# A change to a kernel

A Trainium2 kernel in Tile for eight cores. Each change is traced through the code before it is run; then its result is given, and at the end why.

## The inputs

From the reference program:

~~~python
kernel_name = 'mk_early_fusion_d1_tok_img768_r4_d3c0bb'
~~~

The reference program's inputs, by name, type and shape, before any split over the cores:

~~~text
x: bfloat16 [16, 3, 224, 224]
txt: bfloat16 [16, 128, 192]
L0_tok_W: bfloat16 [192, 768]
L0_tok_b: bfloat16 [192]
L0_tok_class_token: bfloat16 [192]
L0_tok_pos_emb: bfloat16 [197, 192]
L0_attn_sc_token: bfloat16 [1, 196, 192]
L0_attn_W_qkv: bfloat16 [192, 576]
L0_attn_W_proj: bfloat16 [192, 192]
L0_attn_b_proj: bfloat16 [192]
L0_ffn_gate_w: bfloat16 [8, 192]
L0_ffn_w1: bfloat16 [8, 192, 768]
L0_ffn_b1: bfloat16 [8, 768]
L0_ffn_w2: bfloat16 [8, 768, 192]
L0_ffn_b2: bfloat16 [8, 192]
~~~

## The kernel

This version passes the check below.

~~~python
from contextlib import ExitStack
import concourse.bass as bass
from concourse import mybir
from concourse.masks import make_identity, make_upper_triangular
BF = mybir.dt.bfloat16
F32 = mybir.dt.float32
I32 = mybir.dt.int32
AF = mybir.ActivationFunctionType
OP = mybir.AluOpType
AX = mybir.AxisListType
D, H, DH, E, HID = 192, 12, 16, 8, 768
NT = (99, 98, 128)
OFF = (226, 0, 98)
NQ, NK = 325, 521
QT = ((0, 128), (128, 128), (256, 69))
KT = ((0, 128), (128, 128), (256, 128), (384, 128), (512, 9))
def input_shard_spec():
    return {
        "x": (("core_a", "core_b", "hbm"), None, None, None),
        "txt": (("core_a", "core_b", "hbm"), None, None),
    }
def kernel(tc, ins, outs):
    nc = tc.nc
    out = outs[0][:]
    ins = {n: v[:] for n, v in ins.items()}
    with tc.sbuf_pool(name="const", bufs=1) as cp:
        k = load_inputs(tc, nc, ins, cp)
        mine = cp.tile([128, 6, D], BF, name="mine")
        good = fast(tc, nc, k, mine, cp)
        n_good = nc.values_load(good, min_val=0, max_val=128)
        with tc.If(n_good < 128):
            slow(tc, nc, k, mine)
        every = cp.tile([128, 8, 6 * D], BF, name="every")
        with tc.collective(replica_groups=[list(range(8))], shared_outs=[every[:]], sems=1) as cc:
            (recv,) = cc.sems
            cc.remote_dma_broadcast_einops(every[:], mine[:].rearrange("p a d -> p (a d)"), remote_sem=recv,
                                           repeat="R p f -> S p R f")
            cc.wait_inc(recv, 16, acquire=[every[:]])
        ov = out.rearrange("(r s) n d -> n r s d", s=2)
        ev = every[:].rearrange("p r (s t d) -> p r s t d", s=2, t=3)
        for s in range(2):
            nc.sync.dma_start(out=ov[1:99, :, s, :], in_=ev[0:98, :, s, 0, :])
            nc.scalar.dma_start(out=ov[0:1, :, s, :], in_=ev[98:99, :, s, 0, :])
            nc.scalar.dma_start(out=ov[99:197, :, s, :], in_=ev[0:98, :, s, 1, :])
            nc.sync.dma_start(out=ov[197:325, :, s, :], in_=ev[0:128, :, s, 2, :])
class K:
    pass
def row(v):
    return v.rearrange("(o d) -> o d", o=1)
def load_inputs(tc, nc, ins, cp):
    k = K()
    k.ins = ins
    x = ins["x"]
    k.x = [cp.tile([96, 14, 224], BF, name="x_sb%d" % b) for b in range(2)]
    def load_x(b, hh, eng):
        for c in range(3):
            src = x[b, c].rearrange("(g q) w -> q g w", q=16)
            eng.dma_start(out=k.x[b][32 * c + hh:32 * c + 32:2, :, 0:216], in_=src[:, :, 8 * hh:8 * hh + 216])
    k.w = cp.tile([96, 2, 768], BF, name="w_sb")
    nc.scalar.dma_start(out=k.w[:], in_=ins["L0_tok_W"].rearrange("(a p) f -> p a f", p=96))
    load_x(0, 0, nc.sync)
    load_x(0, 1, nc.scalar)
    k.txt = cp.tile([128, 2, D], BF, name="txt")
    nc.sync.dma_start(out=k.txt[:], in_=ins["txt"].rearrange("b n d -> n b d"))
    k.ident = cp.tile([128, 128], BF, name="ident")
    make_identity(nc, k.ident[:])
    k.pos = cp.tile([128, 2, D], BF, name="pos")
    pe = ins["L0_tok_pos_emb"]
    nc.gpsimd.dma_start(out=k.pos[0:98, 0, :], in_=pe[1:99, :])
    nc.gpsimd.dma_start(out=k.pos[98:99, 0, :], in_=pe[0:1, :])
    nc.gpsimd.dma_start(out=k.pos[0:98, 1, :], in_=pe[99:197, :])
    k.sc = cp.tile([98, 2, D], BF, name="sc")
    nc.scalar.dma_start(out=k.sc[:], in_=ins["L0_attn_sc_token"][0].rearrange("(a p) d -> p a d", p=98))
    wq = ins["L0_attn_W_qkv"].rearrange("(a p) f -> p a f", p=96)
    k.wqk = cp.tile([96, 2, 4, 128], BF, name="wqk")
    nc.vector.memset(k.wqk[:, :, :, 96:128], 0.0)
    k.wv = cp.tile([96, 2, D], BF, name="wv")
    for a in range(2):
        nc.sync.dma_start(out=k.wqk[:, a, :, 0:96], in_=wq[:, a, 0:2 * D].rearrange("p (i f) -> p i f", f=96))
    nc.sync.dma_start(out=k.wv[:], in_=wq[:, :, 2 * D:3 * D])
    k.bmov = cp.tile([96, D], BF, name="bmov")
    nc.vector.memset(k.bmov[:], 0.0)
    nc.scalar.dma_start(out=k.bmov[0:1, :], in_=row(ins["L0_tok_b"]))
    nc.scalar.dma_start(out=k.bmov[1:2, :], in_=row(ins["L0_tok_class_token"]))
    k.gw = cp.tile([8, D], BF, name="gw")
    nc.scalar.dma_start(out=k.gw[:], in_=ins["L0_ffn_gate_w"])
    load_x(1, 0, nc.sync)
    load_x(1, 1, nc.sync)
    k.wp = cp.tile([97, 2, D], BF, name="wp")
    nc.sync.dma_start(out=k.wp[0:96, :, :], in_=ins["L0_attn_W_proj"].rearrange("(a p) f -> p a f", p=96))
    nc.sync.dma_start(out=k.wp[96:97, 1, :], in_=row(ins["L0_attn_b_proj"]))
    k.w1 = cp.tile([97, E, 2, HID], BF, name="w1")
    k.w2 = cp.tile([128, E, 6, D], BF, name="w2")
    k.b2 = cp.tile([128, D], BF, name="b2")
    nc.vector.memset(k.b2[:], 0.0)
    nc.sync.dma_start(out=k.b2[0:8, :], in_=ins["L0_ffn_b2"])
    nc.sync.dma_start(out=k.w1[96:97, :, 1, :], in_=ins["L0_ffn_b1"].flatten().rearrange("(o e f) -> o e f", o=1, e=E))
    for e in range(0, E, 4):
        nc.sync.dma_start(out=k.w1[0:96, e:e + 4, :, :],
                          in_=ins["L0_ffn_w1"][e:e + 4].rearrange("e (a p) f -> p e a f", p=96))
        nc.sync.dma_start(out=k.w2[:, e:e + 4, :, :],
                          in_=ins["L0_ffn_w2"][e:e + 4].rearrange("e (a p) f -> p e a f", p=128))
    return k
def constants(tc, nc, k, cp):
    k.bst = cp.tile([96, 99], BF, name="bst")
    nc.vector.memset(k.bst[:], 0.0)
    nc.vector.memset(k.bst[0:2, 98:99], 1.0)
    nc.vector.memset(k.bst[0:1, 0:98], 1.0)
    nc.vector.memset(k.bst[0:1, 98:99], 0.0)
    k.hm = cp.tile([128, 6], F32, name="hm")
    nc.vector.reduce_sum(k.hm[:], k.ident[:, 0:96].rearrange("p (j d) -> p j d", d=16), axis=AX.X)
    k.bm = cp.tile([108, H], F32, name="bm")
    nc.vector.reduce_sum(k.bm[:], k.ident[0:108, 0:108].rearrange("p (j d) -> p j d", d=9), axis=AX.X)
    k.h0 = cp.tile([128, 6, D], F32, name="h0")
    k.h1 = cp.tile([128, 6, D], F32, name="h1")
    k.tri = cp.tile([128, 128], BF, name="tri")
    k.ones = cp.tile([128, 128], BF, name="ones")
    k.iota = cp.tile([128, 128], BF, name="iota")
    k.io = cp.tile([128, 128], F32, name="io")
    k.rec = cp.tile([128, 2, 2, 3, 6], F32, name="rec")
    k.pm = cp.tile([128, 2, 3, E], F32, name="pm")
def late_constants(nc, k, mine):
    make_upper_triangular(nc, k.tri[:])
    nc.gpsimd.memset(k.ones[:], 1.0)
    nc.gpsimd.iota(k.io[:], pattern=[[1, 128]], base=1, channel_multiplier=0, allow_small_or_imprecise_dtypes=True)
    nc.gpsimd.tensor_copy(k.iota[:], k.io[:])
    nc.gpsimd.memset(k.rec[:], 1.0)
    nc.gpsimd.memset(k.pm[:], 0.0)
    nc.gpsimd.memset(mine[:], 0.0)
def fast(tc, nc, k, mine, cp):
    nc.scalar.preload_act_table_set("natural_log_exp_and_others")
    constants(tc, nc, k, cp)
    with tc.sbuf_pool(name="f_one", bufs=1) as p1, tc.sbuf_pool(name="f_two", bufs=2) as p2, \
            tc.sbuf_pool(name="f_many", bufs=4) as pn, \
            tc.psum_pool(name="f_big", bufs=2) as pb, tc.psum_pool(name="f_acc", bufs=1) as pa, \
            tc.psum_pool(name="f_m", bufs=3) as pm, ExitStack() as ctx:
        f = K()
        f.p1, f.p2, f.pn, f.pb, f.pa, f.pm = p1, p2, pn, pb, pa, pm
        ctx.enter_context(tc.manual_schedule(engines={mybir.EngineType.PE, mybir.EngineType.Activation}))
        buffers(nc, f)
        weights_T(nc, k, f, cp)
        for s in range(2):
            nc.gpsimd.tensor_copy(k.h0[:, s * 3 + 2, :], k.txt[:, s, :])
        for _ in embed(nc, k, f, 0):
            pass
        shared_T(nc, k, f)
        pre = qkv(nc, k, f, 0)
        next(pre)
        shared_keys(nc, k, f)
        for _ in pre:
            pass
        late_constants(nc, k, mine)
        late_buffers(nc, f)
        side = Side()
        for s, i in attention(nc, k, f):
            if (s, i) == (0, 1):
                side.start(embed(nc, k, f, 1), qkv(nc, k, f, 1))
            elif (s, i) == (0, 21):
                side.drain()
            elif (s, i) == (1, 1):
                side.start(post(nc, k, f, 0))
            side.step()
        side.drain()
        side.start(post(nc, k, f, 1))
        for _ in experts(nc, k, f, 0, mine):
            side.step()
        side.drain()
        for _ in experts(nc, k, f, 1, mine):
            pass
        ok = p1.tile([128, 72 + 48], F32, name="ok")
        o1 = p1.tile([128, 72], F32, name="o1")
        rec = k.rec[:].rearrange("p a b c d -> p (a b c d)")
        nc.vector.tensor_scalar(o1[:], rec, 1e-30, None, OP.is_ge)
        nc.vector.scalar_tensor_tensor(ok[:, 0:72], rec, 1e20, o1[:], OP.is_le, OP.mult)
        nc.vector.tensor_scalar(ok[:, 72:120], k.pm[:].rearrange("p a b c -> p (a b c)"), 128.5, None, OP.is_le)
        okp = p1.tile([128, 1], F32, name="okp")
        nc.vector.tensor_reduce(okp[:], ok[:], axis=AX.X, op=OP.min)
        okb = p1.tile([128, 1], BF, name="okb")
        nc.vector.tensor_copy(okb[:], okp[:])
        pg = pm.tile([128, 512], F32, name="m")
        nc.tensor.matmul(pg[:, 0:1], k.ones[:], okb[:], start=True, stop=True)
        good = cp.tile([1, 1], I32, name="good")
        nc.vector.tensor_copy(good[:], pg[0:1, 0:1])
    return good[:]
class Side:
    def __init__(self):
        self.stages, self.wait = [], 0
    def start(self, *stages):
        self.stages, self.wait = list(stages), 0
    def step(self):
        while self.stages and self.wait <= 0:
            self.wait = next(self.stages[0], None)
            if self.wait is None:
                self.stages.pop(0)
                self.wait = 0
        self.wait -= 1
    def drain(self):
        for st in self.stages:
            for _ in st:
                pass
        self.stages = []
def buffers(nc, f):
    p1 = f.p1
    f.kT = [p1.tile([128, 2, NK + 7], BF, name="kT%d" % s) for s in range(2)]
    f.qm = [p1.tile([128, H, NQ + 3], BF, name="qm%d" % s) for s in range(2)]
    f.q = [p1.tile([128, 2, NQ + 3], BF, name="q%d" % s) for s in range(2)]
    f.va = [p1.tile([128, 3, H, 17], BF, name="va%d" % s) for s in range(2)]
    f.oT = [p1.tile([97, 2, NQ], BF, name="oT%d" % s) for s in range(2)]
    f.xn2 = [p1.tile([128, 3, D + 2], BF, name="xn2%d" % s) for s in range(2)]
    f.g = [p1.tile([128, 3, 128], BF, name="g%d" % s) for s in range(2)]
    f.lg = [p1.tile([128, 3, E], F32, name="lg%d" % s) for s in range(2)]
    f.o = [p1.tile([128, 3, D], BF, name="o%d" % s) for s in range(2)]
    f.kl = p1.tile([128, 2, H, 9], BF, name="kl")
    f.vs = p1.tile([128, H, 17], BF, name="vs")
    nc.vector.memset(f.vs[:, :, 16:17], 1.0)
    nc.vector.memset(f.kl[:], 0.0)
    for s in range(2):
        nc.vector.memset(f.va[s][:, :, :, 16:17], 1.0)
def late_buffers(nc, f):
    for s in range(2):
        nc.gpsimd.memset(f.oT[s][96:97, 1, :], 1.0)
        nc.gpsimd.memset(f.xn2[s][:, :, D:D + 2], 1.0)
        nc.gpsimd.memset(f.g[s][:], 0.0)
        nc.gpsimd.memset(f.lg[s][:], 0.0)
def weights_T(nc, k, f, cp):
    k.wT = cp.tile([96, 8, D], BF, name="wT")
    k.gwT = cp.tile([96, 2, 8], BF, name="gwT")
    k.scT = cp.tile([96, 2, 196], BF, name="scT")
    wv = k.w[:].rearrange("e a (q j) -> e a q j", j=8)
    for j2 in range(2):
        m = f.pm.tile([128, 512], F32, name="m")
        pt = m[:].bitcast(BF)
        for jj in range(4):
            for a in range(2):
                nc.tensor.transpose(pt[0:96, jj * D + a * 96:jj * D + (a + 1) * 96], wv[:, a, :, j2 * 4 + jj], k.ident[0:96, 0:96])
        nc.vector.tensor_copy(k.wT[:, 4 * j2:4 * j2 + 4, :].rearrange("p j d -> p (j d)"), pt[0:96, 0:4 * D])
def shared_T(nc, k, f):
    m = f.pm.tile([128, 512], F32, name="m")
    pc = m[:].bitcast(BF)
    for a in range(2):
        for i in range(2):
            nc.tensor.transpose(pc[0:96, a * 196 + i * 98:a * 196 + (i + 1) * 98], k.sc[:, i, a * 96:(a + 1) * 96], k.ident[0:98, 0:98])
        nc.tensor.transpose(pc[0:96, 400 + a * 8:408 + a * 8], k.gw[:, a * 96:(a + 1) * 96], k.ident[0:8, 0:8])
    nc.vector.tensor_copy(k.scT[:].rearrange("p a d -> p (a d)"), pc[0:96, 0:392])
    nc.vector.tensor_copy(k.gwT[:].rearrange("p a d -> p (a d)"), pc[0:96, 400:416])
def shared_keys(nc, k, f):
    f.vl = f.p1.tile([108, H, 17], BF, name="vl")
    xrep = f.p1.tile([96, 2, H, 9], BF, name="xrep")
    for a in range(2):
        nc.gpsimd.tensor_copy(xrep[:, a, :, :], k.scT[:, a:a + 1, 187:196].broadcast_to([96, H, 9]))
    for c in range(2):
        m = f.pm.tile([128, 512], F32, name="m")
        for a in range(2):
            nc.tensor.matmul(m[:, 0:196], k.wqk[:, a, 2 + c, :], k.scT[:, a, :], start=a == 0, stop=a == 1)
        nc.vector.tensor_copy(f.kT[0][:, c, NQ:NK], m[:, 0:196])
        nc.gpsimd.tensor_copy(f.kT[1][:, c, NQ:NK], f.kT[0][:, c, NQ:NK])
        nc.vector.tensor_mul(f.kl[:, c, 6 * c:6 * c + 6, :], f.kT[0][:, c:c + 1, 512:NK].broadcast_to([128, 6, 9]),
                             k.hm[:].unsqueeze(2).broadcast_to([128, 6, 9]))
    m = f.pm.tile([128, 512], F32, name="m")
    for a in range(2):
        nc.tensor.matmul(m[:, 0:D], k.scT[:, a, 59:187], k.wv[:, a, :], start=a == 0, stop=a == 1)
    nc.vector.tensor_copy(f.vs[:, :, 0:16], m[:, 0:D].rearrange("p (h d) -> p h d", d=16))
    m = f.pm.tile([128, 512], F32, name="m")
    for a in range(2):
        nc.tensor.matmul(m[0:108, 0:D], xrep[:, a, :, :].rearrange("p h j -> p (h j)"), k.wv[:, a, :],
                         start=a == 0, stop=a == 1)
    nc.vector.tensor_mul(f.vl[:, :, 0:16], m[0:108, 0:D].rearrange("p (h d) -> p h d", d=16),
                         k.bm[:].unsqueeze(2).broadcast_to([108, H, 16]))
    nc.vector.tensor_copy(f.vl[:, :, 16:17], k.bm[:].unsqueeze(2))
def embed(nc, k, f, s):
    xv = k.x[s][:].rearrange("p g (w j) -> p (g w) j", j=16)
    for t in range(2):
        m = f.pm.tile([128, 512], F32, name="m")
        n = NT[t]
        nc.tensor.matmul(m[0:n, 0:D], k.bst[:, 0:n], k.bmov[:], start=True, stop=False)
        for j in range(8):
            nc.tensor.matmul(m[0:98, 0:D], xv[:, t * 98:(t + 1) * 98, j], k.wT[:, j, :], start=False, stop=j == 7)
        nc.vector.tensor_add(k.h0[0:n, s * 3 + t, :], m[0:n, 0:D], k.pos[0:n, t, :])
        yield 1
def transposed(nc, k, f, src, dst):
    for a in range(2):
        m = f.pm.tile([128, 512], F32, name="m")
        pt = m[:].bitcast(BF)
        for t in range(3):
            n = NT[t]
            nc.tensor.transpose(pt[0:96, OFF[t]:OFF[t] + n], src[0:n, t, a * 96:(a + 1) * 96], k.ident[0:n, 0:n])
        nc.vector.tensor_copy(dst[0:96, a, 0:NQ], pt[0:96, 0:NQ])
def qkv(nc, k, f, s):
    xn = f.p2.tile([128, 3, D], BF, name="xn")
    layernorm(nc, f.p2, k.h0, s, xn, act=s == 0)
    xT = f.p2.tile([96, 2, 384], BF, name="xT")
    nc.gpsimd.tensor_copy(xT[:, :, NQ:384], k.scT[:, :, 0:59])
    yield 5
    transposed(nc, k, f, xn, xT)
    yield 2
    for c in range(2):
        m = f.pm.tile([128, 512], F32, name="m")
        for a in range(2):
            nc.tensor.matmul(m[:, 0:NQ], k.wqk[:, a, c, :], xT[:, a, 0:NQ], start=a == 0, stop=a == 1)
        if s == 0:
            nc.scalar.copy(f.q[s][:, c, 0:NQ], m[:, 0:NQ])
        else:
            nc.vector.tensor_copy(f.q[s][:, c, 0:NQ], m[:, 0:NQ])
        yield 1
        m = f.pm.tile([128, 512], F32, name="m")
        for a in range(2):
            nc.tensor.matmul(m[:, 0:NQ], k.wqk[:, a, 2 + c, :], xT[:, a, 0:NQ], start=a == 0, stop=a == 1)
        nc.vector.tensor_copy(f.kT[s][:, c, 0:NQ], m[:, 0:NQ])
        for j in range(6):
            nc.vector.tensor_scalar_mul(f.qm[s][:, 6 * c + j, 0:NQ], f.q[s][:, c, 0:NQ], k.hm[:, j:j + 1])
        yield 1
    for i in range(3):
        m = f.pm.tile([128, 512], F32, name="m")
        for a in range(2):
            nc.tensor.matmul(m[:, 0:D], xT[:, a, i * 128:(i + 1) * 128], k.wv[:, a, :], start=a == 0, stop=a == 1)
        nc.vector.tensor_copy(f.va[s][:, i, :, 0:16], m[:, 0:D].rearrange("p (h d) -> p h d", d=16))
        yield 1
def attention(nc, k, f):
    units = []
    for s in range(2):
        units.append((s, None, None, None))
        units += [(s, g, hp, kt) for g in range(2) for hp in range(3) for kt in range(4)]
    probs, acc = {}, [None]
    pl = [f.p2.tile([108, NQ], BF, name="pl") for s in range(2)]
    def scores(unit):
        s, g, hp, kt = unit
        u = f.pb.tile([128, 2, 512], F32, name="u")
        if g is None:
            for c in range(2):
                nc.tensor.matmul(u[0:108, 0, 0:NQ], f.kl[:, c, :, :].rearrange("p h j -> p (h j)"), f.q[s][:, c, 0:NQ],
                                 start=c == 0, stop=c == 1)
            nc.scalar.activation(pl[s][:], u[0:108, 0, 0:NQ], AF.Exp, scale=0.25)
            return
        for hh in range(2):
            nc.tensor.matmul(u[:, hh, 0:NQ], f.kT[s][:, g, kt * 128:(kt + 1) * 128], f.qm[s][:, 6 * g + 2 * hp + hh, 0:NQ],
                             start=True, stop=True)
        e = f.pn.tile([128, 2, NQ], BF, name="e")
        nc.scalar.activation(e[:], u[:, :, 0:NQ], AF.Exp, scale=0.25)
        probs[unit] = e
    def values(unit):
        s, g, hp, kt = unit
        if g is None:
            return
        if (hp, kt) == (0, 0):
            acc[0] = f.pa.tile([128, 3, 6, 17], F32, name="acc")
            for i, (q0, nq) in enumerate(QT):
                nc.tensor.matmul(acc[0][0:nq, i, :, :].rearrange("p h d -> p (h d)"), pl[s][:, q0:q0 + nq],
                                 f.vl[:, 6 * g:6 * g + 6, :].rearrange("p h d -> p (h d)"), start=i == 0, stop=False,
                                 skip_group_check=True)
        e = probs.pop(unit)
        for hh in range(2):
            h = 2 * hp + hh
            vv = f.va[s][:, kt, 6 * g + h, :] if kt < 3 else f.vs[:, 6 * g + h, :]
            for i, (q0, nq) in enumerate(QT):
                nc.tensor.matmul(acc[0][0:nq, i, h, :], e[:, hh, q0:q0 + nq], vv, start=False,
                                 stop=hp == 2 and kt == 3 and hh == 1, skip_group_check=True)
        if (hp, kt) == (2, 3):
            rec = k.rec[:, s, g, :, :]
            ao = f.p2.tile([128, 3, 6, 17], F32, name="ao")
            for i0, i1, n in ((0, 2, 128), (2, 3, 69)):
                nc.vector.tensor_copy(ao[0:n, i0:i1, :, :], acc[0][0:n, i0:i1, :, :])
            for i0, i1, n in ((0, 2, 128), (2, 3, 69)):
                nc.vector.reciprocal(rec[0:n, i0:i1, :], ao[0:n, i0:i1, :, 16])
                for i in range(i0, i1):
                    nc.vector.tensor_mul(f.o[s][0:n, i, 96 * g:96 * g + 96].rearrange("p (h d) -> p h d", d=16),
                                         ao[0:n, i, :, 0:16], rec[0:n, i, :].unsqueeze(2).broadcast_to([n, 6, 16]))
    scores(units[0])
    scores(units[1])
    for i, unit in enumerate(units):
        if i + 2 < len(units):
            scores(units[i + 2])
        values(unit)
        yield divmod(i, 25)
def post(nc, k, f, s):
    oT, xn, g = f.oT[s], f.xn2[s], f.g[s]
    for a in range(2):
        m = f.pm.tile([128, 512], F32, name="m")
        pt = m[:].bitcast(BF)
        for i, (q0, nq) in enumerate(QT):
            nc.tensor.transpose(pt[0:96, q0:q0 + nq], f.o[s][0:nq, i, a * 96:(a + 1) * 96], k.ident[0:nq, 0:nq])
        nc.vector.tensor_copy(oT[0:96, a, :], pt[0:96, 0:NQ])
    yield 2
    for t in range(3):
        i, n = s * 3 + t, NT[t]
        m = f.pm.tile([128, 512], F32, name="m")
        for a in range(2):
            r = 96 + a
            nc.tensor.matmul(m[0:n, 0:D], oT[0:r, a, OFF[t]:OFF[t] + n], k.wp[0:r, a, :], start=a == 0, stop=a == 1)
        nc.vector.tensor_add(k.h1[0:n, i, :], m[0:n, 0:D], k.h0[0:n, i, :])
    layernorm(nc, f.p2, k.h1, s, xn)
    yield 6
    xT = f.p2.tile([96, 2, NQ], BF, name="xT2")
    transposed(nc, k, f, xn, xT)
    yield 2
    pg = f.pm.tile([128, 512], F32, name="m")
    lg = f.lg[s]
    for t in range(3):
        n, c = NT[t], OFF[t]
        for a in range(2):
            nc.tensor.matmul(pg[0:n, t * E:(t + 1) * E], xT[:, a, c:c + n], k.gwT[:, a, :], start=a == 0, stop=a == 1)
        nc.vector.tensor_copy(lg[0:n, t, :], pg[0:n, t * E:(t + 1) * E])
    m8 = f.p2.tile([128, 3, 8], F32, name="m8")
    ex = f.p2.tile([128, 3, E], F32, name="ex")
    mk = f.p2.tile([128, 3, E], BF, name="mk")
    sm = f.p2.tile([128, 2, 3], F32, name="sm")
    for t in range(3):
        nc.vector.max(m8[:, t, :], lg[:, t, :])
    bc = [128, 3, E]
    nc.vector.tensor_tensor(mk[:], lg[:], m8[:, :, 1:2].broadcast_to(bc), OP.is_ge)
    nc.vector.tensor_sub(ex[:], lg[:], m8[:, :, 0:1].broadcast_to(bc))
    yield 2
    pc = f.pm.tile([128, 512], F32, name="m")
    for t in range(3):
        n = NT[t]
        for b in range(t):
            nc.tensor.matmul(pc[0:n, t * E:(t + 1) * E], k.ones[0:NT[b], 0:n], mk[0:NT[b], b, :], start=b == 0, stop=False)
        nc.tensor.matmul(pc[0:n, t * E:(t + 1) * E], k.tri[0:n, 0:n], mk[0:n, t, :], start=t == 0, stop=True)
        nc.vector.tensor_mul(k.pm[0:n, s, t, :], pc[0:n, t * E:(t + 1) * E], mk[0:n, t, :])
    P = f.p2.tile([128, 3, E, 128], BF, name="P")
    for e in range(E):
        for t in range(3):
            n = NT[t]
            nc.vector.tensor_scalar(P[0:n, t, e, :], k.iota[0:n, :], k.pm[0:n, s, t, e:e + 1], None, OP.is_equal)
    yield 3
    f.xs = f.p2.tile([97, 2, E * 128], BF, name="xs")
    for hf in range(2):
        for a in range(2):
            m = f.pm.tile([128, 512], F32, name="m")
            r = 96 + a
            for t in range(3):
                n = NT[t]
                nc.tensor.matmul(m[0:r, :], xn[0:n, t, a * 96:a * 96 + r], P[0:n, t, 4 * hf:4 * hf + 4, :].rearrange("p e c -> p (e c)"),
                                 start=t == 0, stop=t == 2)
            if s:
                nc.scalar.copy(f.xs[0:r, a, hf * 512:(hf + 1) * 512], m[0:r, :])
            else:
                nc.vector.tensor_copy(f.xs[0:r, a, hf * 512:(hf + 1) * 512], m[0:r, :])
            yield 1
    f.PT = f.p2.tile([128, 3, E, 128], BF, name="PT")
    for t in range(3):
        n = NT[t]
        m = f.pm.tile([128, 512], F32, name="m")
        pt = m[:].bitcast(BF).rearrange("p (e c) -> p e c", e=E)
        for e in range(E):
            nc.tensor.transpose(pt[:, e, 0:n], P[0:n, t, e, :], k.ident[0:n, 0:n])
        nc.vector.tensor_copy(f.PT[:, t, :, 0:n], pt[:, :, 0:n])
        yield 1
    nc.scalar.activation(ex[:], ex[:], AF.Exp)
    nc.vector.reduce_sum(sm[:, 0, :], ex[:], axis=AX.X)
    nc.vector.tensor_mul(ex[:], ex[:], mk[:])
    nc.vector.reduce_sum(sm[:, 1, :], ex[:], axis=AX.X)
    nc.vector.scalar_tensor_tensor(sm[:, 0, :], sm[:, 0, :], 1e-9, sm[:, 1, :], OP.mult, OP.add)
    nc.vector.reciprocal(sm[:, 1, :], sm[:, 0, :])
    nc.vector.tensor_mul(g[:, :, 0:E], ex[:], sm[:, 1, :].unsqueeze(2).broadcast_to(bc))
    yield 2
    pw = f.pm.tile([128, 512], F32, name="m")
    for e in range(E):
        for t in range(3):
            n = NT[t]
            nc.tensor.matmul(pw[:, e:e + 1], P[0:n, t, e, :], g[0:n, t, e:e + 1], start=t == 0, stop=t == 2)
    f.ws = f.p2.tile([128, E], F32, name="ws")
    nc.vector.tensor_copy(f.ws[:], pw[:, 0:E])
    f.gT = f.p2.tile([128, NQ], BF, name="gT")
    m = f.pm.tile([128, 512], F32, name="m")
    pt = m[:].bitcast(BF)
    for t in range(3):
        n = NT[t]
        nc.tensor.transpose(pt[:, OFF[t]:OFF[t] + n], g[0:n, t, :], k.ident[0:n, 0:n])
    nc.vector.tensor_copy(f.gT[:], pt[:, 0:NQ])
def experts(nc, k, f, s, mine):
    xs, PT, ws, gT = f.xs, f.PT, f.ws, f.gT
    Y = f.p2.tile([128, E, D], BF, name="Y")
    hid = {}
    def first(e):
        u = f.pb.tile([128, 2, 512], F32, name="u")
        for c in range(6):
            for a in range(2):
                r = 96 + a
                nc.tensor.matmul(u[:, c // 3, (c % 3) * 128:(c % 3) * 128 + 128], k.w1[0:r, e, a, c * 128:(c + 1) * 128],
                                 xs[0:r, a, e * 128:(e + 1) * 128], start=a == 0, stop=a == 1)
        hid[e] = f.p2.tile([128, 2, 384], BF, name="hT")
        nc.scalar.activation(hid[e][:], u[:, :, 0:384], AF.Gelu)
    first(0)
    for e in range(E):
        if e + 1 < E:
            first(e + 1)
        yield 1
        hT = hid.pop(e)
        m = f.pm.tile([128, 512], F32, name="m")
        for c in range(6):
            nc.tensor.matmul(m[:, 0:D], hT[:, c // 3, (c % 3) * 128:(c % 3) * 128 + 128], k.w2[:, e, c, :], start=c == 0, stop=c == 5)
        nc.vector.tensor_scalar_mul(Y[:, e, :], m[:, 0:D], ws[:, e:e + 1])
        yield 1
    for t in range(3):
        i, n = s * 3 + t, NT[t]
        m = f.pm.tile([128, 512], F32, name="m")
        nc.tensor.matmul(m[0:n, 0:D], gT[:, OFF[t]:OFF[t] + n], k.b2[:], start=True, stop=False)
        for e in range(E):
            nc.tensor.matmul(m[0:n, 0:D], PT[:, t, e, 0:n], Y[:, e, :], start=False, stop=e == E - 1)
        nc.vector.tensor_add(mine[0:n, i, :], m[0:n, 0:D], k.h1[0:n, i, :])
        yield 1
def layernorm(nc, pool, h, s, xn, act=False):
    mv = pool.tile([128, 3, 2], F32, name="mv")
    nc.vector.memset(mv[:], 1.0)
    for t in range(3):
        st = pool.tile([128, 6], F32, name="st")
        n = NT[t]
        nc.vector.bn_stats(st[0:n, :], h[0:n, 3 * s + t, :])
        nc.vector.bn_aggr(mv[0:n, t, :], st[0:n, :])
    v = pool.tile([128, 3], F32, name="v_eps")
    y = pool.tile([128, 3], F32, name="rs")
    w = pool.tile([128, 3], F32, name="nw")
    nc.vector.tensor_scalar_add(v[:], mv[:, :, 1], 1e-5)
    if act:
        nc.scalar.activation(w[:], v[:], AF.Ln)
        nc.scalar.activation(y[:], w[:], AF.Exp, scale=-0.5)
    else:
        rsqrt(nc, v, y, w)
    for t in range(3):
        n = NT[t]
        nc.vector.tensor_scalar(xn[0:n, t, 0:D], h[0:n, 3 * s + t, :], mv[0:n, t, 0:1], y[0:n, t:t + 1],
                                OP.subtract, OP.mult)
def rsqrt(nc, v, y, w):
    nc.vector.tensor_scalar(w[:].bitcast(I32), v[:].bitcast(I32), 1, None, OP.logical_shift_right)
    nc.vector.tensor_scalar(y[:].bitcast(I32), w[:].bitcast(I32), -1, 0x5f3759df, OP.mult, OP.add)
    for _ in range(3):
        nc.vector.scalar_tensor_tensor(w[:], v[:], -0.5, y[:], OP.mult, OP.mult)
        nc.vector.tensor_mul(w[:], w[:], y[:])
        nc.vector.scalar_tensor_tensor(y[:], w[:], 1.5, y[:], OP.add, OP.mult)
def slow(tc, nc, k, mine):
    with tc.sbuf_pool(name="sl_big", bufs=1) as bp, tc.sbuf_pool(name="sl_work", bufs=2) as wp, \
            tc.psum_pool(name="sl_ps", bufs=1) as ps, tc.psum_pool(name="sl_ps2", bufs=2) as ps2:
        wqk = bp.tile([96, 2, 2, H, 32], BF, name="wqk")
        nc.gpsimd.memset(wqk[:], 0.0)
        for i in range(2):
            for a in range(2):
                for c in range(2):
                    nc.gpsimd.tensor_copy(wqk[:, a, i, 6 * c:6 * c + 6, 0:16],
                                          k.wqk[:, a, 2 * i + c, 0:96].rearrange("p (h d) -> p h d", d=16))
        h1 = bp.tile([128, 6, D], F32, name="h1")
        xn2T = bp.tile([97, 2, 2 * NQ], BF, name="xn2T")
        nc.vector.memset(xn2T[96:97, 1, :], 1.0)
        gate = bp.tile([128, 6, E], F32, name="gate")
        for s in range(2):
            slow_attn(tc, nc, k, s, wqk, h1, xn2T, gate, bp, wp, ps, ps2)
        gb = bp.tile([128, 6, E], BF, name="gb")
        gT = bp.tile([8, 2 * NQ], BF, name="gT")
        acc = bp.tile([128, 6, D], F32, name="acc")
        for i in range(6):
            n, c = NT[i % 3], (i // 3) * NQ + OFF[i % 3]
            nc.vector.tensor_copy(gb[0:n, i, :], gate[0:n, i, :])
            pt = ps2.tile([8, 128], BF, name="pf")
            nc.tensor.transpose(pt[:, 0:n], gb[0:n, i, :], k.ident[0:n, 0:n])
            nc.vector.tensor_copy(gT[:, c:c + n], pt[:, 0:n])
            py = ps2.tile([128, D], F32, name="py")
            nc.tensor.matmul(py[0:n, :], gT[:, c:c + n], k.b2[0:8, :], start=True, stop=True)
            nc.vector.tensor_add(h1[0:n, i, :], py[0:n, :], h1[0:n, i, :])
        for e in range(E):
            hT = wp.tile([128, 6, 2 * NQ], BF, name="hT")
            for f in range(6):
                for s in range(2):
                    pf = ps2.tile([128, NQ], F32, name="pf")
                    for a in range(2):
                        r = 96 + a
                        nc.tensor.matmul(pf[:], k.w1[0:r, e, a, f * 128:(f + 1) * 128],
                                         xn2T[0:r, a, s * NQ:(s + 1) * NQ], start=a == 0, stop=a == 1)
                    nc.scalar.activation(hT[:, f, s * NQ:(s + 1) * NQ], pf[:], AF.Gelu)
            for s in range(2):
                for t in range(3):
                    i, n = s * 3 + t, NT[t]
                    py = ps2.tile([128, D], F32, name="py")
                    c = s * NQ + OFF[t]
                    for f in range(6):
                        nc.tensor.matmul(py[0:n, :], hT[:, f, c:c + n], k.w2[:, e, f, :], start=f == 0, stop=f == 5)
                    prev = h1 if e == 0 else acc
                    nc.vector.scalar_tensor_tensor(acc[0:n, i, :], py[0:n, :], gate[0:n, i, e:e + 1],
                                                   prev[0:n, i, :], OP.mult, OP.add)
        for s in range(2):
            for t in range(3):
                i, n = s * 3 + t, NT[t]
                nc.vector.tensor_copy(mine[0:n, i, :], acc[0:n, i, :])
def slow_attn(tc, nc, k, s, wqk, h1, xn2T, gate, bp, wp, ps, ps2):
    xn = wp.tile([128, 3, D], BF, name="xn")
    layernorm(nc, wp, k.h0, s, xn)
    xT = wp.tile([96, 2, NK], BF, name="xT")
    for a in range(2):
        pt = ps2.tile([96, NQ], BF, name="pf")
        for t in range(3):
            n = NT[t]
            nc.tensor.transpose(pt[:, OFF[t]:OFF[t] + n], xn[0:n, t, a * 96:(a + 1) * 96], k.ident[0:n, 0:n])
        nc.vector.tensor_copy(xT[:, a, 0:NQ], pt[:])
    nc.vector.tensor_copy(xT[:, :, NQ:NK], k.scT[:])
    qT = wp.tile([128, 3, NQ], BF, name="qT")
    kT = wp.tile([128, 3, NK], BF, name="kT")
    for g in range(3):
        pq = ps2.tile([128, NQ], F32, name="pf")
        for a in range(2):
            nc.tensor.matmul(pq[:], wqk[:, a, 0, 4 * g:4 * g + 4, :].rearrange("p h d -> p (h d)"), xT[:, a, 0:NQ], start=a == 0, stop=a == 1)
        nc.vector.tensor_copy(qT[:, g, :], pq[:])
        for c0, c1 in ((0, 512), (512, NK)):
            pk = ps2.tile([128, c1 - c0], F32, name="pf")
            for a in range(2):
                nc.tensor.matmul(pk[:], wqk[:, a, 1, 4 * g:4 * g + 4, :].rearrange("p h d -> p (h d)"), xT[:, a, c0:c1], start=a == 0, stop=a == 1)
            nc.vector.tensor_copy(kT[:, g, c0:c1], pk[:])
    v = wp.tile([128, 5, D], BF, name="v")
    for i, (c, n) in enumerate(KT):
        pv = ps2.tile([128, D], F32, name="py")
        for a in range(2):
            nc.tensor.matmul(pv[0:n, :], xT[:, a, c:c + n], k.wv[:, a, :], start=a == 0, stop=a == 1)
        nc.vector.tensor_copy(v[0:n, i, :], pv[0:n, :])
    oT = wp.tile([97, 2, NQ], BF, name="oT")
    nc.vector.memset(oT[96:97, 1, :], 1.0)
    for q0, nq in QT:
        o = wp.tile([128, D], BF, name="o")
        for h in range(H):
            g, j = divmod(h, 4)
            p = slice(32 * j, 32 * j + 32)
            sc = ps.tile([128, 1024], F32, name="sc")
            for c0, c1 in ((0, 512), (512, NK)):
                nc.tensor.matmul(sc[0:nq, c0:c1], qT[p, g, q0:q0 + nq], kT[p, g, c0:c1], start=True, stop=True)
            mx = wp.tile([128, 4], F32, name="mx")
            nc.vector.reduce_max(mx[0:nq, 0:1], sc[0:nq, 0:NK], axis=AX.X)
            nc.vector.tensor_scalar_mul(mx[0:nq, 1:2], mx[0:nq, 0:1], -0.25)
            pr = wp.tile([128, NK], BF, name="pr")
            nc.scalar.activation(pr[0:nq, :], sc[0:nq, 0:NK], AF.Exp, bias=mx[0:nq, 1:2], scale=0.25,
                                 accum_out=mx[0:nq, 2:3])
            nc.vector.reciprocal(mx[0:nq, 3:4], mx[0:nq, 2:3])
            pp = ps.tile([128, 5, 128], BF, name="pp")
            pT = wp.tile([128, 5, 128], BF, name="pT")
            for i, (c, n) in enumerate(KT):
                nc.tensor.transpose(pp[0:n, i, 0:nq], pr[0:nq, c:c + n], k.ident[0:nq, 0:nq])
            nc.vector.tensor_copy(pT[:, 0:4, 0:nq], pp[:, 0:4, 0:nq])
            nc.vector.tensor_copy(pT[0:9, 4, 0:nq], pp[0:9, 4, 0:nq])
            po = ps2.tile([128, D], F32, name="py")
            for i, (c, n) in enumerate(KT):
                nc.tensor.matmul(po[0:nq, 0:16], pT[0:n, i, 0:nq], v[0:n, i, 16 * h:16 * h + 16], start=i == 0, stop=i == 4)
            nc.vector.tensor_scalar_mul(o[0:nq, 16 * h:16 * h + 16], po[0:nq, 0:16], mx[0:nq, 3:4])
        for a in range(2):
            pt = ps2.tile([96, 128], BF, name="pf")
            nc.tensor.transpose(pt[:, 0:nq], o[0:nq, a * 96:(a + 1) * 96], k.ident[0:nq, 0:nq])
            nc.vector.tensor_copy(oT[0:96, a, q0:q0 + nq], pt[:, 0:nq])
    for t in range(3):
        i, n = s * 3 + t, NT[t]
        pp2 = ps2.tile([128, D], F32, name="py")
        for a in range(2):
            r = 96 + a
            nc.tensor.matmul(pp2[0:n, :], oT[0:r, a, OFF[t]:OFF[t] + n], k.wp[0:r, a, :], start=a == 0, stop=a == 1)
        nc.vector.tensor_add(h1[0:n, i, :], pp2[0:n, :], k.h0[0:n, i, :])
    xn2 = wp.tile([128, 3, D], BF, name="xn2")
    layernorm(nc, wp, h1, s, xn2)
    for a in range(2):
        pt = ps2.tile([96, NQ], BF, name="pf")
        for t in range(3):
            n = NT[t]
            nc.tensor.transpose(pt[:, OFF[t]:OFF[t] + n], xn2[0:n, t, a * 96:(a + 1) * 96], k.ident[0:n, 0:n])
        nc.vector.tensor_copy(xn2T[0:96, a, s * NQ:(s + 1) * NQ], pt[:])
    for t in range(3):
        n = NT[t]
        pg = ps2.tile([128, E], F32, name="py")
        c = s * NQ + OFF[t]
        for a in range(2):
            nc.tensor.matmul(pg[0:n, :], xn2T[0:96, a, c:c + n], k.gwT[:, a, :], start=a == 0, stop=a == 1)
        gating(nc, wp, pg, n, gate[:, s * 3 + t, :])
def gating(nc, wp, pg, n, g):
    lg = wp.tile([128, E], F32, name="lg")
    m8 = wp.tile([128, 8], F32, name="m8")
    ex = wp.tile([128, E], F32, name="ex")
    mk = wp.tile([128, E], F32, name="mk")
    sm = wp.tile([128, 4], F32, name="sm")
    nc.vector.tensor_copy(lg[0:n, :], pg[0:n, :])
    nc.vector.max(m8[0:n, :], lg[0:n, :])
    nc.vector.tensor_scalar(ex[0:n, :], lg[0:n, :], m8[0:n, 0:1], None, OP.subtract)
    nc.scalar.activation(ex[0:n, :], ex[0:n, :], AF.Exp, accum_out=sm[0:n, 0:1])
    nc.vector.tensor_scalar(mk[0:n, :], lg[0:n, :], m8[0:n, 1:2], None, OP.is_ge)
    nc.vector.tensor_mul(ex[0:n, :], ex[0:n, :], mk[0:n, :])
    nc.vector.reduce_sum(sm[0:n, 1:2], ex[0:n, :], axis=AX.X)
    nc.vector.scalar_tensor_tensor(sm[0:n, 2:3], sm[0:n, 0:1], 1e-9, sm[0:n, 1:2], OP.mult, OP.add)
    nc.vector.reciprocal(sm[0:n, 3:4], sm[0:n, 2:3])
    nc.vector.tensor_scalar_mul(g[0:n, :], ex[0:n, :], sm[0:n, 3:4])
~~~

## The check

Each version is built for the chip and then run in the instruction-level simulator with its race detector on. The run must end, and the outputs must be finite and agree with the reference within bounds. A version can fail by a data race, a semaphore race, a deadlock, NaN or inf, wrong values, a read of memory that it has not written, or a refusal by the build. The simulator fills memory that was never written with NaN and refuses most reads of bytes that still belong to an earlier tile. Tile gives a tile its slot at its first write; tiles of one tag take their slots in the order in which the code first writes them, while other ready work may be reordered; a deadlock over slots is found when the kernel is built.

## Change 1, to the kernel above

~~~diff
--- before.py
+++ after.py
@@ -64,6 +64,10 @@
     nc.sync.dma_start(out=k.txt[:], in_=ins["txt"].rearrange("b n d -> n b d"))
     k.ident = cp.tile([128, 128], BF, name="ident")
     make_identity(nc, k.ident[:])
+    k.bmov = cp.tile([96, D], BF, name="bmov")
+    nc.vector.memset(k.bmov[:], 0.0)
+    nc.gpsimd.dma_start(out=k.bmov[0:1, :], in_=row(ins["L0_tok_b"]))
+    nc.gpsimd.dma_start(out=k.bmov[1:2, :], in_=row(ins["L0_tok_class_token"]))
     k.pos = cp.tile([128, 2, D], BF, name="pos")
     pe = ins["L0_tok_pos_emb"]
     nc.gpsimd.dma_start(out=k.pos[0:98, 0, :], in_=pe[1:99, :])
@@ -78,10 +82,6 @@
     for a in range(2):
         nc.sync.dma_start(out=k.wqk[:, a, :, 0:96], in_=wq[:, a, 0:2 * D].rearrange("p (i f) -> p i f", f=96))
     nc.sync.dma_start(out=k.wv[:], in_=wq[:, :, 2 * D:3 * D])
-    k.bmov = cp.tile([96, D], BF, name="bmov")
-    nc.vector.memset(k.bmov[:], 0.0)
-    nc.scalar.dma_start(out=k.bmov[0:1, :], in_=row(ins["L0_tok_b"]))
-    nc.scalar.dma_start(out=k.bmov[1:2, :], in_=row(ins["L0_tok_class_token"]))
     k.gw = cp.tile([8, D], BF, name="gw")
     nc.scalar.dma_start(out=k.gw[:], in_=ins["L0_ffn_gate_w"])
     load_x(1, 0, nc.sync)
@@ -137,6 +137,7 @@
         f = K()
         f.p1, f.p2, f.pn, f.pb, f.pa, f.pm = p1, p2, pn, pb, pa, pm
         ctx.enter_context(tc.manual_schedule(engines={mybir.EngineType.PE, mybir.EngineType.Activation}))
+        warm_up(nc, f, 8)
         buffers(nc, f)
         weights_T(nc, k, f, cp)
         for s in range(2):
@@ -152,7 +153,7 @@
         late_constants(nc, k, mine)
         late_buffers(nc, f)
         side = Side()
-        for s, i in attention(nc, k, f):
+        for s, i in attention(tc, nc, k, f):
             if (s, i) == (0, 1):
                 side.start(embed(nc, k, f, 1), qkv(nc, k, f, 1))
             elif (s, i) == (0, 21):
@@ -162,7 +163,7 @@
             side.step()
         side.drain()
         side.start(post(nc, k, f, 1))
-        for _ in experts(nc, k, f, 0, mine):
+        for _ in experts(nc, k, f, 0, mine, late=lambda: gates(nc, f, 1)):
             side.step()
         side.drain()
         for _ in experts(nc, k, f, 1, mine):
@@ -216,6 +217,12 @@
     nc.vector.memset(f.kl[:], 0.0)
     for s in range(2):
         nc.vector.memset(f.va[s][:, :, :, 16:17], 1.0)
+def warm_up(nc, f, n):
+    z = f.p1.tile([128, 512], BF, name="zero")
+    nc.vector.memset(z[:], 0.0)
+    m = f.pm.tile([128, 512], F32, name="m")
+    for _ in range(n):
+        nc.tensor.matmul(m[:], z[:, 0:128], z[:], start=True, stop=True)
 def late_buffers(nc, f):
     for s in range(2):
         nc.gpsimd.memset(f.oT[s][96:97, 1, :], 1.0)
@@ -269,12 +276,14 @@
     nc.vector.tensor_copy(f.vl[:, :, 16:17], k.bm[:].unsqueeze(2))
 def embed(nc, k, f, s):
     xv = k.x[s][:].rearrange("p g (w j) -> p (g w) j", j=16)
-    for t in range(2):
+    for t in (1, 0):
         m = f.pm.tile([128, 512], F32, name="m")
         n = NT[t]
-        nc.tensor.matmul(m[0:n, 0:D], k.bst[:, 0:n], k.bmov[:], start=True, stop=False)
-        for j in range(8):
-            nc.tensor.matmul(m[0:98, 0:D], xv[:, t * 98:(t + 1) * 98, j], k.wT[:, j, :], start=False, stop=j == 7)
+        bias = [(k.bst[:, 0:n], k.bmov[:], n)]
+        parts = [(xv[:, t * 98:(t + 1) * 98, j], k.wT[:, j, :], 98) for j in range(8)]
+        parts = parts + bias if t else bias + parts
+        for i, (l, r, rows) in enumerate(parts):
+            nc.tensor.matmul(m[0:rows, 0:D], l, r, start=i == 0, stop=i == 8)
         nc.vector.tensor_add(k.h0[0:n, s * 3 + t, :], m[0:n, 0:D], k.pos[0:n, t, :])
         yield 1
 def transposed(nc, k, f, src, dst):
@@ -315,7 +324,7 @@
             nc.tensor.matmul(m[:, 0:D], xT[:, a, i * 128:(i + 1) * 128], k.wv[:, a, :], start=a == 0, stop=a == 1)
         nc.vector.tensor_copy(f.va[s][:, i, :, 0:16], m[:, 0:D].rearrange("p (h d) -> p h d", d=16))
         yield 1
-def attention(nc, k, f):
+def attention(tc, nc, k, f):
     units = []
     for s in range(2):
         units.append((s, None, None, None))
@@ -355,15 +364,16 @@
                 nc.tensor.matmul(acc[0][0:nq, i, h, :], e[:, hh, q0:q0 + nq], vv, start=False,
                                  stop=hp == 2 and kt == 3 and hh == 1, skip_group_check=True)
         if (hp, kt) == (2, 3):
-            rec = k.rec[:, s, g, :, :]
-            ao = f.p2.tile([128, 3, 6, 17], F32, name="ao")
-            for i0, i1, n in ((0, 2, 128), (2, 3, 69)):
-                nc.vector.tensor_copy(ao[0:n, i0:i1, :, :], acc[0][0:n, i0:i1, :, :])
-            for i0, i1, n in ((0, 2, 128), (2, 3, 69)):
-                nc.vector.reciprocal(rec[0:n, i0:i1, :], ao[0:n, i0:i1, :, 16])
-                for i in range(i0, i1):
-                    nc.vector.tensor_mul(f.o[s][0:n, i, 96 * g:96 * g + 96].rearrange("p (h d) -> p h d", d=16),
-                                         ao[0:n, i, :, 0:16], rec[0:n, i, :].unsqueeze(2).broadcast_to([n, 6, 16]))
+            with tc.high_priority():
+                rec = k.rec[:, s, g, :, :]
+                ao = f.p2.tile([128, 3, 6, 17], F32, name="ao")
+                for i0, i1, n in ((0, 2, 128), (2, 3, 69)):
+                    nc.vector.tensor_copy(ao[0:n, i0:i1, :, :], acc[0][0:n, i0:i1, :, :])
+                for i0, i1, n in ((0, 2, 128), (2, 3, 69)):
+                    nc.vector.reciprocal(rec[0:n, i0:i1, :], ao[0:n, i0:i1, :, 16])
+                    for i in range(i0, i1):
+                        nc.vector.tensor_mul(f.o[s][0:n, i, 96 * g:96 * g + 96].rearrange("p (h d) -> p h d", d=16),
+                                             ao[0:n, i, :, 0:16], rec[0:n, i, :].unsqueeze(2).broadcast_to([n, 6, 16]))
     scores(units[0])
     scores(units[1])
     for i, unit in enumerate(units):
@@ -388,7 +398,7 @@
             nc.tensor.matmul(m[0:n, 0:D], oT[0:r, a, OFF[t]:OFF[t] + n], k.wp[0:r, a, :], start=a == 0, stop=a == 1)
         nc.vector.tensor_add(k.h1[0:n, i, :], m[0:n, 0:D], k.h0[0:n, i, :])
     layernorm(nc, f.p2, k.h1, s, xn)
-    yield 6
+    yield 7
     xT = f.p2.tile([96, 2, NQ], BF, name="xT2")
     transposed(nc, k, f, xn, xT)
     yield 2
@@ -398,29 +408,34 @@
         n, c = NT[t], OFF[t]
         for a in range(2):
             nc.tensor.matmul(pg[0:n, t * E:(t + 1) * E], xT[:, a, c:c + n], k.gwT[:, a, :], start=a == 0, stop=a == 1)
+    for t in range(3):
+        n = NT[t]
         nc.vector.tensor_copy(lg[0:n, t, :], pg[0:n, t * E:(t + 1) * E])
-    m8 = f.p2.tile([128, 3, 8], F32, name="m8")
-    ex = f.p2.tile([128, 3, E], F32, name="ex")
-    mk = f.p2.tile([128, 3, E], BF, name="mk")
-    sm = f.p2.tile([128, 2, 3], F32, name="sm")
+    f.m8 = m8 = f.p2.tile([128, 3, 8], F32, name="m8")
+    f.mk = mk = f.p2.tile([128, 3, E], BF, name="mk")
     for t in range(3):
         nc.vector.max(m8[:, t, :], lg[:, t, :])
-    bc = [128, 3, E]
-    nc.vector.tensor_tensor(mk[:], lg[:], m8[:, :, 1:2].broadcast_to(bc), OP.is_ge)
-    nc.vector.tensor_sub(ex[:], lg[:], m8[:, :, 0:1].broadcast_to(bc))
-    yield 2
+    nc.vector.tensor_tensor(mk[:], lg[:], m8[:, :, 1:2].broadcast_to([128, 3, E]), OP.is_ge)
+    if s == 0:
+        gates(nc, f, s)
+    yield 3
     pc = f.pm.tile([128, 512], F32, name="m")
     for t in range(3):
         n = NT[t]
         for b in range(t):
             nc.tensor.matmul(pc[0:n, t * E:(t + 1) * E], k.ones[0:NT[b], 0:n], mk[0:NT[b], b, :], start=b == 0, stop=False)
         nc.tensor.matmul(pc[0:n, t * E:(t + 1) * E], k.tri[0:n, 0:n], mk[0:n, t, :], start=t == 0, stop=True)
+    pmb = f.p2.tile([128, 3, E], BF, name="pmb")
+    for t in range(3):
+        n = NT[t]
         nc.vector.tensor_mul(k.pm[0:n, s, t, :], pc[0:n, t * E:(t + 1) * E], mk[0:n, t, :])
-    P = f.p2.tile([128, 3, E, 128], BF, name="P")
-    for e in range(E):
+    nc.vector.tensor_copy(pmb[:], k.pm[:, s, :, :])
+    f.P = P = f.p2.tile([128, 3, E, 128], BF, name="P")
+    for hf in range(2):
         for t in range(3):
             n = NT[t]
-            nc.vector.tensor_scalar(P[0:n, t, e, :], k.iota[0:n, :], k.pm[0:n, s, t, e:e + 1], None, OP.is_equal)
+            nc.vector.tensor_tensor(P[0:n, t, 4 * hf:4 * hf + 4, :], k.iota[0:n, :].unsqueeze(1).broadcast_to([n, 4, 128]),
+                                    pmb[0:n, t, 4 * hf:4 * hf + 4].unsqueeze(2).broadcast_to([n, 4, 128]), OP.is_equal)
     yield 3
     f.xs = f.p2.tile([97, 2, E * 128], BF, name="xs")
     for hf in range(2):
@@ -431,28 +446,28 @@
                 n = NT[t]
                 nc.tensor.matmul(m[0:r, :], xn[0:n, t, a * 96:a * 96 + r], P[0:n, t, 4 * hf:4 * hf + 4, :].rearrange("p e c -> p (e c)"),
                                  start=t == 0, stop=t == 2)
-            if s:
+            if s and a:
                 nc.scalar.copy(f.xs[0:r, a, hf * 512:(hf + 1) * 512], m[0:r, :])
             else:
                 nc.vector.tensor_copy(f.xs[0:r, a, hf * 512:(hf + 1) * 512], m[0:r, :])
             yield 1
-    f.PT = f.p2.tile([128, 3, E, 128], BF, name="PT")
-    for t in range(3):
-        n = NT[t]
-        m = f.pm.tile([128, 512], F32, name="m")
-        pt = m[:].bitcast(BF).rearrange("p (e c) -> p e c", e=E)
-        for e in range(E):
-            nc.tensor.transpose(pt[:, e, 0:n], P[0:n, t, e, :], k.ident[0:n, 0:n])
-        nc.vector.tensor_copy(f.PT[:, t, :, 0:n], pt[:, :, 0:n])
-        yield 1
+    if s == 0:
+        slot_weights(nc, k, f, s)
+def gates(nc, f, s):
+    lg, m8, mk = f.lg[s], f.m8, f.mk
+    bc = [128, 3, E]
+    ex = f.p2.tile([128, 3, E], F32, name="ex")
+    sm = f.p2.tile([128, 2, 3], F32, name="sm")
+    nc.vector.tensor_sub(ex[:], lg[:], m8[:, :, 0:1].broadcast_to(bc))
     nc.scalar.activation(ex[:], ex[:], AF.Exp)
     nc.vector.reduce_sum(sm[:, 0, :], ex[:], axis=AX.X)
     nc.vector.tensor_mul(ex[:], ex[:], mk[:])
     nc.vector.reduce_sum(sm[:, 1, :], ex[:], axis=AX.X)
     nc.vector.scalar_tensor_tensor(sm[:, 0, :], sm[:, 0, :], 1e-9, sm[:, 1, :], OP.mult, OP.add)
     nc.vector.reciprocal(sm[:, 1, :], sm[:, 0, :])
-    nc.vector.tensor_mul(g[:, :, 0:E], ex[:], sm[:, 1, :].unsqueeze(2).broadcast_to(bc))
-    yield 2
+    nc.vector.tensor_mul(f.g[s][:, :, 0:E], ex[:], sm[:, 1, :].unsqueeze(2).broadcast_to(bc))
+def slot_weights(nc, k, f, s):
+    g, P = f.g[s], f.P
     pw = f.pm.tile([128, 512], F32, name="m")
     for e in range(E):
         for t in range(3):
@@ -467,8 +482,9 @@
         n = NT[t]
         nc.tensor.transpose(pt[:, OFF[t]:OFF[t] + n], g[0:n, t, :], k.ident[0:n, 0:n])
     nc.vector.tensor_copy(f.gT[:], pt[:, 0:NQ])
-def experts(nc, k, f, s, mine):
-    xs, PT, ws, gT = f.xs, f.PT, f.ws, f.gT
+def experts(nc, k, f, s, mine, late=None):
+    xs, P = f.xs, f.P
+    PT = f.p2.tile([128, 3, E, 128], BF, name="PT")
     Y = f.p2.tile([128, E, D], BF, name="Y")
     hid = {}
     def first(e):
@@ -484,7 +500,23 @@
     for e in range(E):
         if e + 1 < E:
             first(e + 1)
+        if s and e == 0:
+            slot_weights(nc, k, f, s)
         yield 1
+        if s == 0 and e == 6:
+            late()
+        if e == 0:
+            ws, gT = f.ws, f.gT
+        if 2 <= e < 5:
+            t, n = e - 2, NT[e - 2]
+            m = f.pm.tile([128, 512], F32, name="m")
+            pt = m[:].bitcast(BF).rearrange("p (e c) -> p e c", e=E)
+            for x in range(E):
+                nc.tensor.transpose(pt[:, x, 0:n], P[0:n, t, x, :], k.ident[0:n, 0:n])
+            if s:
+                nc.vector.tensor_copy(PT[:, t, :, 0:n], pt[:, :, 0:n])
+            else:
+                nc.scalar.copy(PT[:, t, :, 0:n], pt[:, :, 0:n])
         hT = hid.pop(e)
         m = f.pm.tile([128, 512], F32, name="m")
         for c in range(6):
@@ -523,7 +555,7 @@
 def rsqrt(nc, v, y, w):
     nc.vector.tensor_scalar(w[:].bitcast(I32), v[:].bitcast(I32), 1, None, OP.logical_shift_right)
     nc.vector.tensor_scalar(y[:].bitcast(I32), w[:].bitcast(I32), -1, 0x5f3759df, OP.mult, OP.add)
-    for _ in range(3):
+    for _ in range(2):
         nc.vector.scalar_tensor_tensor(w[:], v[:], -0.5, y[:], OP.mult, OP.mult)
         nc.vector.tensor_mul(w[:], w[:], y[:])
         nc.vector.scalar_tensor_tensor(y[:], w[:], 1.5, y[:], OP.add, OP.mult)
~~~

### Trace

1. The hunks, in order.
   - `load_inputs`: `bmov` tile, memset and two row DMAs move earlier, onto the gpsimd queue.
   - `fast`: `warm_up(nc, f, 8)`, `tc` passed to `attention`, `late=lambda: gates(nc, f, 1)` passed to `experts`.
   - `warm_up`: new SBUF tile `zero`, one PSUM tile of tag `m`, eight matmuls.
   - `embed`: order t = 1, 0; bias matmul last for t = 1.
   - `attention`: `ao`, `rec` and `f.o` work under `tc.high_priority()`.
   - `post`: yield 6 becomes 7; `lg` copies and `k.pm` products follow all their matmuls; new tile `pmb`; P built by `tensor_tensor`; `xs` copies divided differently; PT removed; the gate arithmetic moves to `gates`, `ws`/`gT` to `slot_weights`.
   - `experts`: `P` read locally, `PT` built at e = 2..4, `ws`, `gT` bound after the first yield.
   - `rsqrt`: two Newton steps.

2. `bmov`. The order is still `memset(k.bmov[:], 0.0)`, then rows 0 and 1 by DMA. Tile tracks the write-after-write and puts the semaphores. The same file already loads `k.pos` with `nc.gpsimd.dma_start` into BF, so dtypes match without a cast. `embed` reads it much later. Closed.

3. `warm_up`. `z` is fully memset before eight matmuls, K = 128, M = 128, N = 512: one bank of 2 KiB. All carry `start=True, stop=True`, so each overwrites. The Trainium skill's PSUM page states that matmuls complete in program order, so these writes are ordered. Could the unread `m` hold a slot? Its last access is the eighth matmul, after which the slot is releasable; tag `m` has 3 slots anyway. PSUM stays 2·2 + 1 + 3 = 8 banks. SBUF grows by 1 KiB for `zero` and about 100 bytes for `pmb`; growth is small against a total near 200 KB, below the roughly 208 KiB usable.

4. `embed`. For t = 1, n = 98: eight pixel matmuls i = 0..7 into rows 0:98, then the bias at i = 8 with stop, rows 98. For t = 0: bias first with rows 99 and start, then eight parts with rows 98; row 98 receives class token from the bias alone. `bst` columns 0:98 select row 0 and column 98 selects row 1. Each group has one start and its own `m`. The sums match; the h0 rows written are the same. Only the yield order differs, and `qkv` runs after both.

5. High priority. Do earlier DVE instructions break slots? `ao` is first written inside; tag `ao` has two slots, used in the order of code, with readers in the same block. `acc[0]` has one slot, freed by the two copies; the next `acc` write on PE follows in program order. The copies depend only on matmuls issued earlier on PE. No cycle. `k.rec`'s memset is an earlier gpsimd write tracked by Tile.

6. `pg` and `pc` read late. In `pc`, t = 1 begins with start at b = 0, which clears bits over the bank after the t = 0 product has been written. Does the t = 0 data survive? The PSUM page says that the bits are cleared, not the data. No group is interleaved: t = 0 is one matmul, t = 1 two, t = 2 three, each finished before the next start. `pw` reads several finished groups of one bank in the same way. `pg` likewise.

7. `pmb`. `nc.vector.tensor_copy(pmb[:], k.pm[:, s, :, :])` reads all 128 partitions, including rows 98/99 upward that the product does not write. `late_constants` has `nc.gpsimd.memset(k.pm[:], 0.0)` before attention, so they hold 0. Rounding to bf16: integers up to 256 are exact; larger ones round to values still above 128 and match no iota value. Equality with iota 1..128 is unchanged. Operand shapes are [n,4,128], all in SBUF from partition 0. Both halves hf = 0, 1 cover e = 0..7.

8. When does `gates(1)` run against its inputs? A yielded v resumes v steps later. `post(1)`: step 1 yields 2, step 3 yields 7, step 10 yields 2, step 12 writes `lg`, `m8`, `mk` and yields 3, step 15 builds P and yields 3, steps 18 to 21 make `xs`, step 22 ends. `experts(0)` yields at e = 6 for the 13th time; step 13 runs, then `late()`. At that point `f.m8`, `f.mk` were rebound at step 12. With 6 instead of 7 it would be step 11, also early enough. `experts(0)` yields 16 + 3 = 19 times; `side.drain()` finishes the rest.

9. Rebinding of f names. `experts(0)` takes `xs, P` at its first next, before any step of `post(1)`. `ws, gT = f.ws, f.gT` at e = 0 comes after step 1, where `post(1)` only made oT; `f.ws` is still the sample 0 tile from `slot_weights` at the end of `post(0)`. `experts(1)` calls `slot_weights(1)` before its first yield and binds after it; `f.P` is then sample 1's and `f.g[1]` was written by `late()`. Both precede the first use of `ws` in Y. `first` uses only `xs`.

10. `PT`. For e = 2, 3, 4, t = 0, 1, 2 and n = 99, 98, 128. `pt` spans 8·128·2 bytes = 2 KiB, one bank. Each transpose fills `pt[:, x, 0:n]`; for n = 99 the odd tail zeroes column 99, which is not another block's. The copy reads 0:n, and the final matmul reads `PT[:, t, e, 0:n]`. ScalarE may read PSUM bf16 and write SBUF. P's first sample remains alive until e = 4 while sample 1's P is written at step 15; tag P has two slots, and so have PT, xs, pmb, m8, mk, ex, sm, ws, gT, one tile per sample each.

11. Could the manual order on PE and ACT deadlock? The `m` tiles are opened and consumed between yields, at most three open: transposes, then Y's `m`; or `pw`, then gT's. ACT's Exp in `gates` waits for DVE `tensor_sub`, whose inputs come from PE work issued earlier. The PT copy on ACT follows transposes already issued; Gelu of e+1 precedes it and depends on earlier matmuls. Code order is a valid schedule.

12. `rsqrt`. The initial error of about 3.4% becomes about 1.8e-3, then about 5e-6, far below bf16's rounding. `xs`: s = 1, a = 0 goes to DVE; every one of four blocks is still written.

13. Weighing: no fault appears. The riskiest access is `gates(nc, f, 1)` reading `f.m8` and `f.mk`; step 12 of `post(1)` precedes the call after step 13, by a margin of one step. What remains is the build's acceptance of `tc.high_priority()` and small numerical drift in routing. The forecast is a pass.

Verdict before the run: it passes the check (chance of passing: 88 in 100).

### Result

The version passed the check.

## Why change 1 passed

A near version read memory that it had not written, or went out of bounds:

~~~text
concourse.bass_interp.WorkerFailure: Worker process crashed during simulation: 1 (exit code 1), 2 (exit code 1), 3 (exit code 1), 4 (exit code 1), 5 (exit code 1), 6 (exit code 1), 7 (exit code 1), 8 (exit code 1)
Worker 1 raised RuntimeError: Attempt to read data for psum tensor m_250 (id: 4) accessed memory that's potentially conflicting with
- m_192 (line 223, id: 1)
(The other workers' errors are in this exception's `raised`, and on stderr.)
~~~

From that version to this one:

~~~diff
--- before.py
+++ after.py
@@ -65,4 +65,8 @@
     k.ident = cp.tile([128, 128], BF, name="ident")
     make_identity(nc, k.ident[:])
+    k.bmov = cp.tile([96, D], BF, name="bmov")
+    nc.vector.memset(k.bmov[:], 0.0)
+    nc.gpsimd.dma_start(out=k.bmov[0:1, :], in_=row(ins["L0_tok_b"]))
+    nc.gpsimd.dma_start(out=k.bmov[1:2, :], in_=row(ins["L0_tok_class_token"]))
     k.pos = cp.tile([128, 2, D], BF, name="pos")
     pe = ins["L0_tok_pos_emb"]
@@ -79,8 +83,4 @@
         nc.sync.dma_start(out=k.wqk[:, a, :, 0:96], in_=wq[:, a, 0:2 * D].rearrange("p (i f) -> p i f", f=96))
     nc.sync.dma_start(out=k.wv[:], in_=wq[:, :, 2 * D:3 * D])
-    k.bmov = cp.tile([96, D], BF, name="bmov")
-    nc.vector.memset(k.bmov[:], 0.0)
-    nc.scalar.dma_start(out=k.bmov[0:1, :], in_=row(ins["L0_tok_b"]))
-    nc.scalar.dma_start(out=k.bmov[1:2, :], in_=row(ins["L0_tok_class_token"]))
     k.gw = cp.tile([8, D], BF, name="gw")
     nc.scalar.dma_start(out=k.gw[:], in_=ins["L0_ffn_gate_w"])
@@ -277,11 +277,12 @@
 def embed(nc, k, f, s):
     xv = k.x[s][:].rearrange("p g (w j) -> p (g w) j", j=16)
-    for t in range(2):
+    for t in (1, 0):
         m = f.pm.tile([128, 512], F32, name="m")
         n = NT[t]
-        for j in range(8):
-            nc.tensor.matmul(m[0:98, 0:D], xv[:, t * 98:(t + 1) * 98, j], k.wT[:, j, :], start=j == 0, stop=False,
-                             skip_group_check=True)
-        nc.tensor.matmul(m[0:n, 0:D], k.bst[:, 0:n], k.bmov[:], start=False, stop=True, skip_group_check=True)
+        bias = [(k.bst[:, 0:n], k.bmov[:], n)]
+        parts = [(xv[:, t * 98:(t + 1) * 98, j], k.wT[:, j, :], 98) for j in range(8)]
+        parts = parts + bias if t else bias + parts
+        for i, (l, r, rows) in enumerate(parts):
+            nc.tensor.matmul(m[0:rows, 0:D], l, r, start=i == 0, stop=i == 8)
         nc.vector.tensor_add(k.h0[0:n, s * 3 + t, :], m[0:n, 0:D], k.pos[0:n, t, :])
         yield 1
~~~

The change could most easily have broken in `embed`, tile t = 0, where `NT[0]` is 99 but the pixel matmuls write only `m[0:98, 0:D]`. Row 98, the class token, is written by the bias matmul alone.

In the near version the pixel matmuls came first, and `start=j == 0` opened the group on rows 0:98. The bias then wrote `m[0:n, 0:D]` with `start=False`, so row 98 met no start of its own group. That row was then read, by the accumulation or by the add, and the simulator refused a read of `m_250` because bytes still belonged to `m_192`. The message places `m_192` at line 223, the `m = f.pm.tile(...)` of `warm_up`, which is the first tile of tag `m` and was written on all 128 rows. `weights_T` opens the second and third, so `embed` for t = 0 opens the fourth, which reuses the first of the three slots.

Here `parts = parts + bias if t else bias + parts` puts the bias first for t = 0, so `start=i == 0` falls on a matmul with `rows` 99. For t = 1 both widths are 98, and the bias may come last. The original kernel also began with the bias at `start=True`.

The deciding rule, which fits the message, is that, with `skip_group_check=True` as in the near version, the opening write must cover every row that later `start=False` matmuls write on its columns in the 32-partition quadrants it touches, unless the rows it leaves out were first set to 0.0 through the same tile. By the PSUM page, trn2 clears and sets bits per 32-partition quadrant, so row 98, in the quadrant 96–127, would accumulate onto stale data.

The trace in hindsight. The forecast was right. Step 4 decided it: it counted rows 99 with start for t = 0 and found row 98 filled "from the bias alone". It did not say that bias-first is what protects that row; the near version's run settles that.

The counts of the trace hold. Step 8 says "`experts(0)` yields at e = 6 for the 13th time; step 13 runs, then `late()`", and step 13 repeats the margin "of one step". Two yields per trip and the yield before `late()` do make it the 13th, and the writes come at step 12, so that count stands. Its "With 6 instead of 7 it would be step 11, also early enough" is right too. Two reasons are loose, though their conclusions stand. Step 2 infers from a gpsimd load of `k.pos` that no cast is needed, but the gpsimd queue is the one that can cast; the evidence is that `bmov` was loaded on the scalar queue before, which cannot. Step 10 pairs the life of the first P with the write of the second, but in code order the transposes at e = 4 come after step 9, before the write at step 15.

The pass settles the doubt about `tc.high_priority()`, and routing stayed within bounds.

To carry over. When matmuls of one PSUM accumulation group cover different row counts and their order changes, check that the matmul carrying `start` covers every row that is read afterwards.
